# A change to a kernel

A Trainium2 kernel in raw Bass. Each change is traced through the code before it is run; then its result is given, and at the end why.

## The inputs

From the reference program:

~~~python
kernel_name = 'mk_conv_attn_hybrid_d2_conv_nchw128_r2_bd0cf8'
~~~

The reference program's inputs, by name, type and shape:

~~~text
x: float32 [16, 64, 56, 56]
L0_conv_w2: float32 [64, 64, 1, 3]
L0_conv_p6w: float32 [1, 64, 7, 1]
L0_conv_w7: float32 [64, 1, 1, 5]
L0_conv_w8: float32 [64, 1, 5, 5]
L0_conv_p9w: float32 [1, 1, 7, 64]
L1_attn_mask: bool [4, 2048]
L1_attn_wq_w: float32 [1024, 64]
L1_attn_wq_b: float32 [1024]
L1_attn_wk_w: float32 [1024, 64]
L1_attn_wk_b: float32 [1024]
L1_attn_wv_w: float32 [1024, 64]
L1_attn_wv_b: float32 [1024]
L1_attn_dense_w: float32 [64, 1024]
L1_attn_dense_b: float32 [64]
L1_ffn_gate_w: float32 [32, 64]
L1_ffn_gate_b: float32 [32]
L1_ffn_weight1: float32 [32, 65, 256]
L1_ffn_weight2: float32 [32, 257, 64]
~~~

## The kernel

This version passes the check below. Parts that the changes do not touch are left out, as marked.

~~~python
import math
import concourse.bass as bass
from concourse import mybir
from contextlib import ExitStack
F32, F16, BF16 = mybir.dt.float32, mybir.dt.float16, mybir.dt.bfloat16
ALU = mybir.AluOpType
ACT = mybir.ActivationFunctionType
AX = mybir.AxisListType
P = 128
IMAGES, C, H, W = 16, 64, 56, 56
S = H * W
PAIRS = IMAGES // 2
HEADS = 16
FEAT = HEADS * C
NCHUNK = FEAT // P
ROWS = 8
PIX = ROWS * W
NPIX = S // PIX
TILES = (S + P - 1) // P
LAST = S - (TILES - 1) * P
# ... lines 21 to 27 stand in the diff
PADH, PITCH = H + 8, W + 6
GSIZE = 4 + PADH * PITCH + 8
PADH2, PADW2 = H + 6, W + 4
SPLIT = PITCH // 2
# ... lines 32 to 34 left out
STRIP = 32
TURN = STRIP // 2
STRIPS = P // STRIP
# ... lines 38 to 50 left out
HALVES = (slice(0, C), slice(C, P))
CORR_SCALE = -1.0 / math.sqrt(S * 7 * C)
FIRST_TAPS = TAPS[:25 - DIAGONALS] + TAPS[25:]
FIRST_PIECES = len(FIRST_TAPS) * NG
STATS_TILE, MEAN_TILE, CENTRE_TILE, VAR_TILE, SPREAD_TILE, NORM_TILE = 3, 13, 13, 15, 16, 18
K_PIECES, FRONT_PIECES, Q_PIECES, DRAIN_PIECES = 1, PIECES, (1, 0, 0, 1), 1
# ... lines 57 to 67 stand in the diff
CONV_PARTS += [((H - ROWS, H - ROWS // 2), ROWS // 2)]
def slot_of_step(j, lag):
    return j >= lag and (j - lag) % 4 == 0 and (j - lag) // 4 < STEPS
def tile_rows(t):
    return LAST if t == TILES - 1 else P
class Signal:
    def __init__(self, sem, per_pair, setup=0, unit=1):
        self.sem, self.per, self.setup, self.unit = sem, per_pair, setup, unit
    def first(self, n):
        return self.sem, n * self.unit
    def at(self, pair, n):
        return self.sem, pair * (self.per * self.unit) + (self.setup + n) * self.unit
    def after(self, n):
# ... lines 81 to 87 stand in the diff
        def sb(name, shape, dtype=F32):
            return ctx.enter_context(nc.sbuf_tensor(name, shape, dtype))
        def signal(name, per_pair=0, setup=0, unit=1):
            return Signal(ctx.enter_context(nc.semaphore(name)), per_pair, setup, unit)
# ... lines 92 to 94 left out
        def g_window(row, col, rows):
# ... lines 96 to 98 left out
        QSIZE = NCHUNK * PIX
# ... lines 100 to 103 left out
        E = region[:, QSIZE:QSIZE + 2 * FEAT].rearrange("p (b f) -> p b f", b=2)
# ... lines 105 to 121 left out
        KK = [small[:, 2 * FEAT + i * NCHUNK * STRIP:2 * FEAT + (i + 1) * NCHUNK * STRIP]
              .rearrange("p (c m) -> p c m", m=STRIP) for i in range(2)]
        uhl = UHL[:, :, :, :].rearrange("p g s c -> p (g s c)")
        L2 = uhl.bitcast(F32)[0:C, 0:S]
        PRODUCT = [uhl.bitcast(F32)[:, i * 2 * PIX:(i + 1) * 2 * PIX] for i in range(3)]
        EQ = sb("EQ", [P, 2, 2, PIX])
        WKH, WKL, WQH, WQL = (sb(n, [P, FEAT], F16) for n in ("WKH", "WKL", "WQH", "WQL"))
        BD = sb("BD", [P, HEADS, P + 2])
        D7 = sb("D7", [P, C])
# ... lines 131 to 151 stand in the diff
        W7C = sb("W7C", [P, 5])
        DBC = sb("DBC", [P, 1])
        GBC = sb("GBC", [C, 1])
        NEG1 = sb("NEG1", [P, 1])
# ... lines 156 to 170 left out
        def back_uses(routing):
            uses = [("t3t", "C"), (("conv", 0), "A"), (("conv", 1), "B"), (("yt", 0), "C"), (("conv", 2), "A"),
# ... lines 173 to 176 left out
        def pair_uses(last):
            uses = []
            for k in range(KTILES):
                uses += [(("kp", k), "AB"[k % 2])]
                uses += [(("yt", YT_TILES.index(k)), "C")] if k in YT_TILES else []
                uses += [(("kv", 0, 0), "C")] if k == 2 else []
                if k in UTS_TILES:
                    uses += [(("uts", i, UTS_TILES.index(k)), "DE"[i]) for i in range(2)]
                uses += [("gmean", "E")] if k == MEAN_TILE and not last else []
                uses += [("gvar", "D")] if k == VAR_TILE and not last else []
                uses += [(("kv", 1, 0), "D"), (("kv", 1, 1), "E")] if k == TILES else []
            uses += [(("m", i, g), misc()) for i in range(2) for g in range(2)]
            for j in range(ALL_SLOTS):
# ... lines 190 to 200 stand in the diff
            return uses + ([(("wt", g), misc()) for g in range(2)] + [("pool", "D"), ("pool_turned", "E")] if last
                           else back_uses(True))
        final_uses = [("hid", "A")] + [(("eo", g), "BC"[g % 2]) for g in range(2)]
        final_uses += [(("add", q, n), "ABC"[(q * NPIX + n) % 3]) for q in range(PAIRS) for n in range(NPIX)]
# ... lines 205 to 210 left out
        for span, uses in spans.items():
# ... lines 212 to 221 left out
        class Here:
# ... lines 223 to 228 left out
            def area(self, key):
                return ps[order[self.span, key][0]]
            def room(self, key):
                a, n = order[self.span, key]
                return emptied_s[a].sem, self.value(a, n - 1 + spare[a])
            def filled(self, key):
                a, n = order[self.span, key]
                return filled_s[a].sem, self.value(a, n)
            def emptied(self, key):
                a, n = order[self.span, key]
                return emptied_s[a].sem, self.value(a, n + spare[a])
# ... lines 240 to 243 left out
            def fill(self, key):
                return filled_s[order[self.span, key][0]].sem, 1
            def empty(self, key):
                return emptied_s[order[self.span, key][0]].sem, 1
# ... lines 248 to 251 left out
        def passed(eng):
            eng.sem_inc(waits_passed.sem, 1)
# ... lines 254 to 273 left out
        u_split = signal("u_split", NG)
        ua_ready = signal("ua_ready", 2 * TILES)
        e_ready = signal("e_ready", 2 * TILES)
        kv_used = signal("kv_used", 2 * (TILES - 1))
# ... lines 278 to 285 stand in the diff
        exp_ready = signal("exp_ready", 2)
        w_ready = signal("w_ready", 1)
        w_stored = signal("w_stored", 1, setup=1, unit=16)
        w1_loaded = signal("w1_loaded", unit=16)
        w2_loaded = signal("w2_loaded", unit=16 * 3)
        o_stored = signal("o_stored", unit=16)
# ... lines 292 to 330 left out
        def _(sp):
# ... lines 332 to 345 left out
            sp.sem_inc(w_stored.sem, 16)
            for dst, src in loads:
                sp.dma_start(dst, src).then_inc(loaded.sem, 16)
            sp.dma_start(X, x_v[0:P, :]).then_inc(x_loaded.sem, 16)
            sp.wait_ge(*zeroed.first(1))
            for i in range(2):
                sp.dma_start(GWB[i * EXPERTS:(i + 1) * EXPERTS, i * C:(i + 1) * C],
                             gate_w).then_inc(loaded.sem, 16)
            assert len(loads) + 2 == loaded.unit // 16, len(loads)
            def pair_of_images(here):
                pair = here.pair
                for w in here.all_before():
                    sp.wait_ge(*w)
                    passed(sp)
                if here.span == "loop":
# ... lines 361 to 366 stand in the diff
                    sp.dma_start(t_keep[bass.ds(pair * P, P), :], Y[:, :]).then_inc(t_stored.sem, 16)
                    sp.wait_ge(*w_ready.at(pair, 1))
                    sp.dma_start(w_keep[bass.ds(pair * C, C), :], EW).then_inc(w_stored.sem, 16)
            with sp.Fori(0, PAIRS - 1) as pair:
# ... lines 371 to 373 left out
            def last_load(k):
                b, n = last_buffer(k)
                q = LAST_ORDER[k]
                sp.dma_start(LT[b], t_keep[q * P:(q + 1) * P, :]).then_inc(last_t[b - 1].sem, 16)
                if k == BACK:
                    sp.wait_ge(*end.emptied("hid"))
                sp.dma_start(LW[b], w_keep[q * C:(q + 1) * C, :]).then_inc(last_w[b - 1].sem, 16)
            sp.wait_ge(*t_stored.at(PAIRS - 1, 0))
            sp.wait_ge(*w_stored.at(PAIRS - 1, 0))
            last_load(1)
            for w in Here("last").all_emptied([("lg", g) for g in range(NG)]):
                sp.wait_ge(*w)
            last_load(2)
            sp.wait_ge(*w_ready.at(PAIRS - 1, 1))
            last_load(3)
            sp.wait_ge(*Here("last").emptied("pool_turned"))
# ... lines 390 to 395 left out
            for w in end.all_emptied([("eo", 0), ("eo", 1)]):
                sp.wait_ge(*w)
            sp.dma_start(o_keep, EO).then_inc(o_stored.sem, 16)
            sp.wait_ge(*o_stored.after(1))
            sp.wait_ge(*od_zeroed.after(1))
# ... lines 401 to 406 left out
            for k in range(PAIRS):
                b, n = last_buffer(k)
                q = LAST_ORDER[k]
                for w in end.all_emptied([("add", k, n) for n in range(NPIX)]):
                    sp.wait_ge(*w)
                sp.dma_start(out_v[q * P:(q + 1) * P, :], LT[b]).then_inc(last_out[b].sem, 16)
                if 2 <= k < PAIRS - BACK + 1:
                    last, turns = last_buffer(k - 1)
                    sp.wait_ge(*last_out[last].after(turns))
                    last_load(k - 1 + BACK)
            for b in range(1 + BACK):
                sp.wait_ge(*last_out[b].after(sum(last_buffer(k)[0] == b for k in range(PAIRS))))
        @block.gpsimd
# ... lines 420 to 426 stand in the diff
            pool.memset(ST[:, :, :, :], 1.0).then_inc(zeroed.sem, 1)
            pool.memset(arena[:, S:], 0.0)
            pool.memset(small[:, 2 * FEAT:], 0.0)
            for u in (region, un2):
# ... lines 431 to 433 left out
            def deviations(sums, std, pair, g, turn):
# ... lines 435 to 439 left out
                pool.tensor_tensor(out=ST[:, g % 2, 3, :], in0=ST[:, g % 2, 2, :], op=ALU.pow,
                                   in1=NEGH[:, 0:1].broadcast_to([P, 2 * GROUP])).then_inc(std.sem, 1)
            def group_norm(here):
                pool.wait_ge(*here.emptied("gvar"))
                pool.tensor_tensor(out=MV[:, 7:8], in0=MV[:, 6:7], in1=NEGH[:, 0:1], op=ALU.pow)\
                    .then_inc(gn_scale.sem, 1)
            def pair_of_images(here):
                pair = here.pair
                def tap_sum(m):
# ... lines 449 to 453 left out
                    pool.tensor_tensor(out=X[:, cut], in0=X[:, cut], in1=PRODUCT[m % 3],
                                       op=ALU.add).then_inc(pool_taps.sem, 1)
                for k in range(KTILES):
# ... lines 457 to 462 left out
                    pool.tensor_tensor(
                        out=UA[0:r, k % 3], op=ALU.mult,
                        in0=UN[1][0:r, 2 * t + i:2 * t + i + 1, :].broadcast_to([r, 2, C]),
                        in1=CS[0:r, t, :].unsqueeze(2).broadcast_to([r, 2, C]),
                    ).then_inc(ua_ready.sem, 1)
                    if k in STD_TILES:
                        deviations(ln1_sums, ln1_std, pair, STD_TILES.index(k), variance.at(pair, STD_TILES.index(k) - 1))
                    if here.span == "loop" and k == SPREAD_TILE:
# ... lines 471 to 498 stand in the diff
                        deviations(ln2_sums, ln2_std, pair, LN2_SLOTS[j - 5], variance.at(pair, 3 + LN2_SLOTS[j - 5]))
                deviations(ln2_sums, ln2_std, pair, NG - 1, variance.at(pair, 2 + NG))
                for g in range(2) if here.span == "loop" else ():
# ... lines 502 to 508 left out
            pool.wait_ge(*Here("last").emptied("pool_turned"))
            pool.memset(OD, 0.0).then_inc(od_zeroed.sem, 1)
        @block.scalar
        def _(act):
            act.wait_ge(*zeroed.first(1))
            act.wait_ge(*loaded.first(1))
            def front(here, groups):
                for g in groups:
                    key, (parts, rows) = ("t2", g), CONV_PARTS[g]
                    act.wait_ge(*here.filled(key))
# ... lines 519 to 523 left out
                    ins.then_inc(*here.empty(key))
            def tokens(here, which, g):
                key, (t, m) = ({1: "yt", 2: "yt2"}[which], g), GROUPS[g]
                act.wait_ge(*here.filled(key))
# ... lines 528 to 532 left out
                ins.then_inc(*here.empty(key))
# ... lines 534 to 538 left out
            def split_tokens(here, g):
                for i in range(2):
                    key, (t, m) = ("uts", i, g), GROUPS[g]
                    n = min(S - t * P, m * P)
                    act.wait_ge(*here.filled(key))
                    act.activation(UTS[i][:, t * P:t * P + n], here.area(key)[:, 0:512].bitcast(F16)[:, 0:n],
                                   ACT.Copy).then_inc(*here.empty(key))
            def routing_weights(here):
                for g in range(2):
                    key, m = ("wt", g), (16 if g == 0 else TILES - 16)
                    act.wait_ge(*here.filled(key))
# ... lines 550 to 554 left out
                    ins.then_inc(*here.empty(key))
            def columns(here):
                for g, (j, m) in enumerate(COLGROUPS):
                    key = ("ucol", g)
                    act.wait_ge(*here.filled(key))
                    act.activation(UCOL[0:HALFP, j:j + m, :],
                                   here.area(key)[0:HALFP, 0:m * P].rearrange("p (j c) -> p j c", c=P),
                                   ACT.Copy).then_inc(*here.empty(key))
# ... lines 563 to 588 left out
            def products_out(here, i):
                for b in range(1 + i):
                    key = ("kv", i, b)
                    wide = FEAT // (1 + i)
                    act.wait_ge(*here.filled(key))
                    act.activation(AT[i][:, b * wide:(b + 1) * wide], here.area(key)[:, 0:wide], ACT.Copy)\
                        .then_inc(*here.empty(key))
            def pair_of_images(here):
                pair = here.pair
                for k in range(KTILES):
                    r = tile_rows(k % TILES)
                    act.wait_ge(*here.filled(("kp", k)))
# ... lines 601 to 613 left out
                for j in range(ALL_SLOTS):
                    if j < SLOTS:
                        key = ("qp", *divmod(j, 4))
                        act.wait_ge(*here.filled(key))
# ... lines 618 to 628 left out
                for g, (t, m) in enumerate(GROUPS):
                    key, n = ("u2", g), min(S - t * P, m * P)
                    act.wait_ge(*here.filled(key))
                    act.activation(U2[:, t * P:t * P + n], here.area(key)[:, 0:n], ACT.Copy)\
                        .then_inc(*here.empty(key))
                for g in range(NG):
                    key = ("lg", g)
                    act.wait_ge(*here.filled(key))
# ... lines 637 to 639 left out
                    ins.then_inc(*here.empty(key))
# ... lines 641 to 654 left out
            act.wait_ge(*end.filled("hid"))
            act.activation(HID, end.area("hid")[:, :].rearrange("p (a e b) -> p a e b", a=2, b=IMAGES),
                           ACT.Gelu).then_inc(*end.empty("hid"))
        @block.vector
        def _(dve):
            links = [0]
            now = [vstep.first]
            def link(ins):
                links[0] += 1
                ins.then_inc(vstep.sem, 1)
                dve.wait_ge(*now[0](links[0]))
# ... lines 666 to 676 left out
            for k in range(3):
                for i in range(2):
                    half = slice(i * C, (i + 1) * C)
                    link(dve.tensor_copy(W2B[half, k, i, :], W2N[half, :, k]))
            dve.tensor_copy(IDH[:, :], IDN[:, :]).then_inc(prepared.sem, 1)
            link(dve.tensor_scalar(P9T[:, :, :], P9N, CORR_SCALE, None, ALU.mult))
            for half in HALVES:
                link(dve.tensor_scalar(D7[half, :], IDN[half, half], W7C[half, 2:3], None, ALU.mult))
                link(dve.tensor_tensor(
                    out=DIAG[half], op=ALU.mult,
# ... lines 687 to 701 stand in the diff
            link(dve.tensor_tensor(out=BOTH[:, :], in0=IDN[:, 0:C], in1=IDN[:, C:P], op=ALU.add))
            link(dve.tensor_copy(BD[:, :, P], IDN[:, C - 1:C].broadcast_to([P, HEADS])))
            link(dve.tensor_copy(BD[:, :, P + 1], IDN[:, P - 1:P].broadcast_to([P, HEADS])))
            start = Here("setup")
            for n, hi, lo in (("wk", WKH, WKL), ("wq", WQH, WQL)):
                dve.wait_ge(*start.filled(n))
                link(dve.tensor_copy(hi[:, :], start.area(n)[:, :]))
                dve.tensor_tensor(out=lo[:, :], in0=start.area(n)[:, :], in1=hi[:, :], op=ALU.subtract)\
                    .then_inc(*start.empty(n))
            dve.wait_ge(*start.filled("wd"))
            dve.tensor_copy(WDT, start.area("wd")[:, 0:NCHUNK * C].rearrange("p (c o) -> p c o", o=C))\
                .then_inc(*start.empty("wd"))
            dve.wait_ge(*start.filled("vd"))
# ... lines 715 to 720 left out
            ins.then_inc(*start.empty("vd"))
            dve.wait_ge(*start.filled("w2"))
            dve.tensor_copy(W2T[:, :, :], start.area("w2")[:, 0:3 * P].rearrange("p (k o) -> p k o", k=3))\
                .then_inc(*start.empty("w2"))
            dve.wait_ge(*start.filled("gw"))
            dve.tensor_copy(GWT[:, :], start.area("gw")[:, 0:C]).then_inc(*start.empty("gw"))
            dve.wait_ge(*zeroed.first(2))
            def group_norm(pair, n):
                if n == 0:
                    dve.wait_ge(*x_loaded.at(pair, 1))
                dve.bn_stats(out=BS[:, n, :], in_=X[:, n * PIX:(n + 1) * PIX]).then_inc(stats.sem, 1)
# ... lines 732 to 735 left out
            def group_norm_variance(here):
                dve.wait_ge(*here.filled("gmean"))
# ... lines 738 to 740 left out
                dve.tensor_tensor(out=MV[:, 5:6], in0=MV[:, 4:5], in1=MV[:, 1:2], op=ALU.add)\
                    .then_inc(*here.empty("gmean"))
            def group_norm_spread(here):
                dve.wait_ge(*here.filled("gvar"))
                dve.tensor_scalar(MV[:, 6:7], here.area("gvar")[:, 0:1], GN_EPS, None, ALU.add)\
                    .then_inc(*here.empty("gvar"))
            def group_norm_apply(pair):
                dve.wait_ge(*gn_scale.at(pair, 1))
                dve.tensor_scalar(g_window(4, 0, H), X.rearrange("p (h w) -> p h w", w=W),
                                  MV[:, 2:3], MV[:, 7:8], ALU.subtract, ALU.mult).then_inc(g_ready.sem, 1)
            piece = [0]
            def depthwise(here, pair, count, limit=PIECES):
                first = here.span == "setup"
                end = min(piece[0] + count, FIRST_PIECES if first else limit)
                for m in range(piece[0], end):
# ... lines 756 to 772 left out
                    rows = min(2 * ROWS, H - row)
                    if which == 8:
                        window, w = g_window(row + 2 * (k // 5), 2 * (k % 5) - 4, rows), W8C
                    else:
                        window, w = T2[:, row + 3:row + rows + 3, k:k + W], W7C
                        if k == 0:
                            dve.wait_ge(*here.emptied(("t2", g)))
                    chunk = X[:, row * W:(row + rows) * W].rearrange("p (h w) -> p h w", w=W)
                    dve.scalar_tensor_tensor(out=chunk, in0=window, scalar=w[:, k:k + 1], in1=chunk,
                                             op0=ALU.mult, op1=ALU.add).then_inc(taps_done.sem, 1)
                piece[0] = end
            def taps(here):
                dve.wait_ge(*here.filled("t3"))
# ... lines 786 to 792 left out
                dve.tensor_tensor(out=L10[:, 3, :], in0=L10[:, 3, :], in1=D7[:, :], op=ALU.add)\
                    .then_inc(*here.empty("t3"))
                dve.wait_ge(*here.filled("t3t"))
# ... lines 796 to 800 left out
                ins.then_inc(*here.empty("t3t"))
            def conv_residual(here, pair, g):
                key, (parts, rows) = ("conv", g), CONV_PARTS[g]
                dve.wait_ge(*here.filled(key))
# ... lines 805 to 813 left out
                ins.then_inc(*here.empty(key))
            def norm_part(here, which, sums, g, part):
# ... lines 816 to 818 left out
                if part == 0:
                    dve.wait_ge(*here.emptied(({1: "yt", 2: "yt2"}[which], g)))
# ... lines 821 to 866 left out
            def pool_sums(here):
                dve.wait_ge(*here.filled("pool"))
                dve.tensor_copy(OS[:, 1, 0:P], here.area("pool")[:, 0:P]).then_inc(*here.empty("pool"))
            def pooled(here):
                dve.wait_ge(*here.filled("pool_turned"))
# ... lines 872 to 875 left out
                ins.then_inc(*here.empty("pool_turned"))
# ... lines 877 to 901 left out
            def k_features(here, k):
# ... lines 903 to 908 left out
                dve.scalar_tensor_tensor(out=KT[0:r, k % 3], in0=E[0:r, k % 2], scalar=1.0,
                                         in1=here.area(key)[0:r, :], op0=ALU.min, op1=ALU.max)\
                    .then_inc(*here.empty(key))
            def head_matrices(here, i):
                for g in range(2):
                    key = ("m", i, g)
                    dve.wait_ge(*here.filled(key))
# ... lines 916 to 922 left out
                    ins.then_inc(*here.empty(key))
            def q_features(here, s, cc):
                n, key = 4 * s + cc, ("qp", s, cc)
                dve.wait_ge(*eq_ready.at(here.pair, n + 1))
                if s >= 3:
                    dve.wait_ge(*(here.filled(("out", s - 3)) if cc == 3
                                  else q_used.at(here.pair, 3 * (s - 3) + cc + 1)))
                dve.scalar_tensor_tensor(
                    out=Q[s % 3][:, 2 * cc:2 * cc + 2, :], in0=EQ[:, cc % 2], scalar=1.0,
# ... lines 932 to 943 stand in the diff
                dve.tensor_tensor(out=DS[:, :], in0=here.area(("den", s))[:, 0:PIX],
                                  in1=CST[:, n * PIX:(n + 1) * PIX], op=ALU.mult)\
# ... lines 946 to 957 stand in the diff
                dve.wait_ge(*here.filled(("out", s)))
                dve.tensor_tensor(out=OS[:, s % 2], in0=here.area(("out", s))[:, 0:PIX],
                                  in1=CST[:, n * PIX:(n + 1) * PIX], op=ALU.mult)\
                    .then_inc(*here.empty(("out", s)))
            def out_residual(here, n):
                cut = slice(n * PIX, (n + 1) * PIX)
                dve.wait_ge(*here.filled(("fold", n)))
                dve.scalar_tensor_tensor(out=Y[:, cut], in0=here.area(("fold", n))[:, 0:PIX],
                                         scalar=DBC[:, 0:1], in1=Y[:, cut], op0=ALU.add, op1=ALU.add)\
                    .then_inc(*here.empty(("fold", n)))
            def pair_of_images(here):
# ... lines 969 to 991 left out
                for j in range(ALL_SLOTS):
# ... lines 993 to 1009 left out
                    if j - 7 in LN2_SLOTS:
                        norm_scale(2, ln2_std, pair, LN2_SLOTS[j - 7]).then_inc(un2_ready.sem, 1)
# ... lines 1012 to 1042 left out
            for g in range(2):
                dve.wait_ge(*end.filled(("eo", g)))
                dve.tensor_copy(EO[:, 16 * g:16 * g + 16, :],
                                end.area(("eo", g))[0:IMAGES, :].rearrange("p (e o) -> p e o", o=C))\
                    .then_inc(*end.empty(("eo", g)))
            for k in range(PAIRS):
# ... lines 1049 to 1051 left out
                for n in range(NPIX):
                    key, cut = ("add", k, n), slice(n * PIX, (n + 1) * PIX)
                    dve.wait_ge(*end.filled(key))
                    dve.tensor_tensor(out=LT[b][:, cut], in0=end.area(key)[:, 0:PIX], in1=LT[b][:, cut],
                                      op=ALU.add).then_inc(*end.empty(key))
        @block.tensor
        def _(pe):
# ... lines 1059 to 1061 left out
            for m, (n, w) in enumerate((("wk", "k"), ("wq", "q"))):
# ... lines 1063 to 1066 left out
                ins.then_inc(*start.fill(n))
            for c in range(NCHUNK):
                ins = pe.transpose(start.area("wd")[:, c * C:(c + 1) * C], DN[:, c * P:(c + 1) * P], IDN[0:C, 0:C])
            ins.then_inc(*start.fill("wd"))
            pe.wait_ge(*prepared.first(4))
            pe.wait_ge(*start.emptied("wd"))
            pe.wait_ge(*start.room("vd"))
# ... lines 1074 to 1079 left out
            ins.then_inc(*start.fill("vd"))
            pe.wait_ge(*start.room("w2"))
# ... lines 1082 to 1168 left out
            def split_tokens(here, pair, g):
                pe.wait_ge(*u_split.at(pair, g + 1))
                for i in range(2):
                    key, (t, m) = ("uts", i, g), GROUPS[g]
                    pe.wait_ge(*here.room(key))
# ... lines 1174 to 1179 left out
                    ins.then_inc(*here.fill(key))
            def routing_weights(here):
                pe.wait_ge(*w_ready.at(here.pair, 1))
                for g in range(2):
                    key = ("wt", g)
                    pe.wait_ge(*here.room(key))
# ... lines 1186 to 1190 left out
                    ins.then_inc(*here.fill(key))
            def pool_tokens(here):
                for w in here.all_emptied([("wt", 0), ("wt", 1)]):
                    pe.wait_ge(*w)
                pe.wait_ge(*here.room("pool"))
# ... lines 1196 to 1200 left out
                ins.then_inc(*here.fill("pool"))
            def pool_turned(here):
                pe.wait_ge(*here.emptied("pool"))
                pe.wait_ge(*here.room("pool_turned"))
# ... lines 1205 to 1209 left out
                ins.then_inc(*here.fill("pool_turned"))
            def back(here, pair, routing):
# ... lines 1212 to 1214 left out
                for g in (0, 1):
                    pe.wait_ge(*here.emptied(("conv", g)))
# ... lines 1217 to 1227 left out
            def k_project(here, k):
# ... lines 1229 to 1233 left out
                pe.wait_ge(*here.room(key))
# ... lines 1235 to 1239 left out
                ins.then_inc(*here.fill(key))
            def k_products(here, k):
                i, t = divmod(k, TILES)
                r = tile_rows(t)
                if t == 0:
                    for b in range(1 + i):
                        pe.wait_ge(*here.room(("kv", i, b)))
                pe.wait_ge(*here.emptied(("kp", k)))
                pe.wait_ge(*ua_ready.at(here.pair, k + 1))
                for n in range(2):
# ... lines 1250 to 1254 left out
                    if t == TILES - 1 and (i or n):
                        ins.then_inc(*here.fill(("kv", i, n if i else 0)))
                if t < TILES - 1:
                    ins.then_inc(kv_used.sem, 1)
            def head_matrices(here, i):
                for b in range(1 + i):
                    pe.wait_ge(*here.emptied(("kv", i, b)))
                for g in range(2):
                    key = ("m", i, g)
                    pe.wait_ge(*here.room(key))
# ... lines 1265 to 1269 left out
                    ins.then_inc(*here.fill(key))
            def q_project(here, s, cc):
                n, i = divmod(s, 2)
                key = ("qp", s, cc)
                pe.wait_ge(*here.room(key))
# ... lines 1275 to 1279 left out
                ins.then_inc(*here.fill(key))
            def q_denominators(here, s, g):
                key, i = ("den", s), s % 2
                if g == 0:
                    pe.wait_ge(*here.room(key))
# ... lines 1285 to 1290 left out
                for j in range(STRIPS):
                    c = STRIPS * g + j
                    ins = pe.matmul(here.area(key)[j * STRIP:(j + 1) * STRIP, 0:PIX], KK[i][:, c, :],
                                    Q[s % 3][:, c, :], start=g == 0, stop=g == 1)
                if g == 1:
                    ins.then_inc(*here.fill(key))
            def q_sums(here, s):
# ... lines 1298 to 1325 stand in the diff
                if cc == 3:
                    ins.then_inc(*here.fill(key))
                else:
                    ins.then_inc(q_used.sem, 1)
            def q_fold(here, n):
                key = ("fold", n)
                pe.wait_ge(*here.emptied(("out", 2 * n + 1)))
                pe.wait_ge(*here.room(key))
# ... lines 1334 to 1336 left out
                ins.then_inc(*here.fill(key))
            def pair_of_images(here):
# ... lines 1339 to 1352 left out
                    if here.span == "loop" and k == VAR_TILE:
                        group_norm(here, pair + 1, "gvar")
                for i in range(2):
                    head_matrices(here, i)
# ... lines 1357 to 1364 stand in the diff
                        pe.wait_ge(*here.emptied(("fold", min(2 * LN2_SLOTS[j] + 1, NPIX - 1))))
                        to_tokens(here, 2, LN2_SLOTS[j])
                    if slot_of_step(j, SUM_LAG):
                        q_sums(here, (j - SUM_LAG) // 4)
                    if slot_of_step(j, DEN_LAG):
                        q_denominators(here, (j - DEN_LAG) // 4, 1)
# ... lines 1371 to 1378 left out
                for g, (t, m) in enumerate(GROUPS):
                    key = ("u2", g)
                    pe.wait_ge(*un2_ready.at(pair, g + 1))
                    pe.wait_ge(*here.room(key))
# ... lines 1383 to 1387 left out
                    ins.then_inc(*here.fill(key))
                for w in here.all_emptied([("u2", g) for g in range(NG)]):
                    pe.wait_ge(*w)
                for g in range(NG):
                    key = ("lg", g)
                    pe.wait_ge(*here.room(key))
# ... lines 1394 to 1396 left out
                    ins.then_inc(*here.fill(key))
# ... lines 1398 to 1413 left out
            pe.wait_ge(*end.room("hid"))
            pe.wait_ge(*Here("last").emptied("pool_turned"))
# ... lines 1416 to 1420 left out
            ins.then_inc(*end.fill("hid"))
            pe.wait_ge(*end.emptied("hid"))
            pe.wait_ge(*ones_ready.after(1))
            pe.wait_ge(*w2_loaded.after(1))
            for g in range(2):
                key = ("eo", g)
                pe.wait_ge(*end.room(key))
# ... lines 1428 to 1432 left out
                ins.then_inc(*end.fill(key))
            pe.wait_ge(*od_loaded.after(1))
            for k in range(PAIRS):
# ... lines 1436 to 1438 left out
                    pe.wait_ge(*last_w[source - 1].after(turns))
                for n in range(NPIX):
                    key = ("add", k, n)
                    pe.wait_ge(*end.room(key))
# ... lines 1443 to 1449 stand in the diff
        "L1_attn_wq_b", "L1_attn_wk_w", "L1_attn_wk_b", "L1_attn_wv_w", "L1_attn_wv_b", "L1_attn_dense_w",
        "L1_attn_dense_b", "L1_ffn_gate_w", "L1_ffn_gate_b", "L1_ffn_weight1", "L1_ffn_weight2"]
def shape_constants():
    import numpy as np
# ... lines 1454 to 1464 left out
def kernel(**inputs):
# ... lines 1466 to 1470 left out
    arrays, args = {}, []
# ... lines 1472 to 1474 left out
    for name, a in arrays.items():
        args.append(nc.dram_tensor(name, a.shape, mybir.dt.from_np(a.dtype), kind="ExternalInput").ap())
    args.append(nc.dram_tensor("out", (IMAGES, C, H, W), F32, kind="ExternalOutput").ap())
# ... lines 1478 to 1483 stand in the diff
~~~

## The check

Each version is built for the chip and then run in the instruction-level simulator with its race detector on. The run must end, and the outputs must be finite and agree with the reference within bounds. A version can fail by a data race, a semaphore race, a deadlock, NaN or inf, wrong values, a read of memory that it has not written, or a refusal by the build. The simulator fills memory that was never written with NaN and refuses most reads of bytes that still belong to an earlier tile.

## Change 1, to the kernel above

~~~diff
--- before.py
+++ after.py
@@ -21,7 +21,7 @@
 GROUP = 2 * PIX // P
 GROUPS = [(g, min(GROUP, TILES - g)) for g in range(0, TILES, GROUP)]
 NG = len(GROUPS)
-SUB = PIX // 2
+SUB = PIX // 4
 COLGROUP = 8
 STEPS = 2 * NPIX
 EXPERTS, HIDDEN = 32, 256
@@ -57,11 +57,11 @@
 PRODUCT_TILE, PRODUCT_SLOT, POOL_LAG = 20, 3, 4
 TILE_PRODUCTS = KTILES - PRODUCT_TILE
 SLOTS = 4 * STEPS
-DEN_LAG, SUM_LAG, RECIP_LAG, RB_LAG, OUT_LAG, PARTS_LAG, FOLD_LAG = 4, 5, 6, 8, 9, 13, 18
+DEN_LAG, SUM_LAG, RECIP_LAG, RB_LAG, OUT_LAG, PARTS_LAG, FOLD_LAG = 4, 5, 6, 10, 11, 15, 20
 FOLD_SLOTS = {8 * n + FOLD_LAG: n for n in range(NPIX)}
 FRONT_SLOTS = {SLOTS + s: g for g, s in enumerate((1, 3, 5, 7))}
-LN2_SLOTS = {27: 0, 43: 1, 59: 2, 67: 3}
-ALL_SLOTS = 68
+LN2_SLOTS = {29: 0, 45: 1, 61: 2, 69: 3}
+ALL_SLOTS = 70
 BACK = 4
 LN_EPS, GN_EPS, DEN_EPS = 1e-5, 1e-5, 1e-5
 CONV_PARTS = [((2 * g * ROWS, (2 * g + 1) * ROWS), ROWS) for g in range(NG - 1)]
@@ -81,7 +81,7 @@
         return self.sem, (self.setup + PAIRS * self.per + n) * self.unit
 def program(nc, x, w2, p6w, w7, w8, p9w, wq_w, wq_b, wk_w, wk_b, wv_w, wv_b, dense_w, dense_b,
             gate_w, gate_b, weight1, weight2, ident_c, avg_c, cst_c, cs_c,
-            out, t_keep, w_keep, o_keep):
+            out, t_keep, w_keep, o_keep, r_keep):
     ctx = ExitStack()
     with ctx:
         ctx.enter_context(nc.allow_non_contiguous_dma(reason="small weights"))
@@ -131,21 +131,20 @@
         W2T = sb("W2T", [P, 3, P])
         P9T = sb("P9T", [P, 7, C])
         L10 = sb("L10", [P, 7, C])
-        SELB = sb("SELB", [96, 2, HEADS, C], BF16)
+        RB = sb("RB", [P, 4, 2 * PIX])
         CST = sb("CST", [P, S])
         CS = sb("CS", [P, TILES, 2])
         IDN = sb("IDN", [P, P])
         IDH = sb("IDH", [P, P], F16)
         AVG = sb("AVG", [P, P])
-        SEL = sb("SEL", [P, 2, 3, 2, HEADS])
+        SEL = sb("SEL", [P, STRIP])
         FOLD = sb("FOLD", [P, C])
         GWT = sb("GWT", [P, C])
         BOTH = sb("BOTH", [P, C])
         UA = sb("UA", [P, 3, 2, C])
         DS = sb("DS", [P, PIX])
         OS = sb("OS", [P, 2, PIX])
-        RR = sb("RR", [96, 3, SUB])
-        RS3 = sb("RS3", [96, 2, SUB], BF16)
+        RR = sb("RR", [P, 2, SUB])
         PT = sb("PT", [C + 1, EXPERTS, IMAGES])
         P6 = sb("P6", [P, 7])
         W8C = sb("W8C", [P, 25])
@@ -190,11 +189,10 @@
                 uses += [(("qp", *divmod(j, 4)), "AB"[j % 2])] if j < SLOTS else []
                 uses += [(("fold", FOLD_SLOTS[j]), "E")] if j in FOLD_SLOTS else []
                 uses += [(("yt2", LN2_SLOTS[j]), "A")] if j in LN2_SLOTS else []
-                uses += [(("rb", *divmod(j - RB_LAG, 4)), "C")] if 0 <= j - RB_LAG < SLOTS else []
                 uses += [(("dsum", (j - SUM_LAG) // 4), "E")] if slot_of_step(j, SUM_LAG) else []
                 uses += [(("den", (j - 2) // 4), "E")] if slot_of_step(j, 2) else []
                 uses += [(("t2", FRONT_SLOTS[j]), "AB"[FRONT_SLOTS[j] % 2])] if j in FRONT_SLOTS and not last else []
-                uses += [(("out", (j - OUT_LAG) // 4), "D")] if slot_of_step(j, OUT_LAG) else []
+                uses += [(("out", (j - OUT_LAG) // 4), "DC"[(j - OUT_LAG) // 4 % 2])] if slot_of_step(j, OUT_LAG) else []
             uses += [] if last else correlation_uses()
             uses += [(("u2", g), misc()) for g in range(NG)]
             uses += [(("lg", g), misc()) for g in range(NG)]
@@ -278,8 +276,9 @@
         q_used = signal("q_used", 3 * STEPS)
         eq_ready = signal("eq_ready", 4 * STEPS)
         recip_ready = signal("recip_ready", STEPS)
-        gstep = signal("gstep", 3 * STEPS)
-        split_ready = signal("split_ready", STEPS)
+        recip_stored = signal("recip_stored", STEPS, unit=16 * STRIPS)
+        spread_loaded = [signal(f"spread_loaded{h}", STEPS, unit=16 * 2) for h in range(2)]
+        scaled = signal("scaled", 4 * STEPS)
         t_stored = signal("t_stored", 1, unit=16)
         lmax_ready = signal("lmax_ready", 1)
         l2_ready = signal("l2_ready", 1)
@@ -361,6 +360,24 @@
                     sp.dma_start(X, x_v[bass.ds((pair + 1) * P, P), :]).then_inc(x_loaded.sem, 16)
                 else:
                     sp.dma_start(W1S, weight1.rearrange("e d h -> d e h")).then_inc(w1_loaded.sem, 16)
+                for s in range(STEPS):
+                    sp.wait_ge(*recip_ready.at(pair, s + 1))
+                    passed(sp)
+                    for q in range(STRIPS):
+                        sp.dma_start(r_keep[HEADS * (s % 2):HEADS * (s % 2 + 1), q * SUB:(q + 1) * SUB],
+                                     RR[q * STRIP:q * STRIP + HEADS, 1]).then_inc(recip_stored.sem, 16)
+                    sp.wait_ge(*recip_stored.at(pair, s + 1))
+                    passed(sp)
+                    for h in range(2):
+                        if s >= 1:
+                            sp.wait_ge(*scaled.at(pair, 4 * (s - 1) + 2 * h + 2))
+                            passed(sp)
+                        for i in range(2):
+                            at = HEADS * (s % 2) + 8 * h + i
+                            sp.dma_start(RB[HALVES[i], 2 * h:2 * h + 2, :].rearrange("p b (c n) -> p (b c) n", n=PIX),
+                                         bass.AP(r_keep.tensor, r_keep.offset + at * PIX,
+                                                 [[0, C], [2 * PIX, 4], [1, PIX]]))\
+                                .then_inc(spread_loaded[h].sem, 16)
                 sp.wait_ge(*here.emptied(("fold", NPIX - 1)))
                 passed(sp)
                 if here.span == "loop":
@@ -420,7 +437,7 @@
         def _(pool):
             pool.memset(W2B, 0.0)
             pool.memset(GWB, 0.0)
-            pool.memset(SEL[:, :, :, :, :], 0.0)
+            pool.memset(SEL[:, :], 0.0)
             pool.memset(NEG1[:, :], -1.0)
             pool.memset(NEGH[:, :], -0.5)
             pool.memset(BD[:, :, :], 0.0)
@@ -471,28 +488,7 @@
                         group_norm(here)
                     if here.span == "loop" and k >= PRODUCT_TILE:
                         tap_sum(k - PRODUCT_TILE)
-                def split(s):
-                    pool.wait_ge(*recip_ready.at(pair, s + 1))
-                    if s >= 2:
-                        pool.wait_ge(*here.filled(("rb", s - 2, 3)))
-                    passed(pool)
-                    parts = RS3[:, s % 2]
-                    pool.tensor_copy(parts, RR[:, 1]).then_inc(gstep.sem, 1)
-                    pool.wait_ge(*gstep.at(pair, 3 * s + 1))
-                    pool.tensor_tensor(out=RR[:, 2], in0=RR[:, 1], in1=parts,
-                                       op=ALU.subtract).then_inc(gstep.sem, 1)
-                    pool.wait_ge(*gstep.at(pair, 3 * s + 2))
-                    passed(pool)
-                    pool.tensor_copy(parts[32:64], RR[32:64, 2])
-                    pool.tensor_copy(parts[64:96], RR[64:96, 2]).then_inc(gstep.sem, 1)
-                    pool.wait_ge(*gstep.at(pair, 3 * s + 3))
-                    pool.tensor_tensor(out=parts[64:96], in0=RR[64:96, 2], in1=parts[64:96],
-                                       op=ALU.subtract).then_inc(split_ready.sem, 1)
-                    pool.wait_ge(*split_ready.at(pair, s + 1))
-                    passed(pool)
                 for j in range(ALL_SLOTS):
-                    if slot_of_step(j, RECIP_LAG + 1):
-                        split((j - RECIP_LAG - 1) // 4)
                     if here.span == "loop" and POOL_LAG <= j < POOL_LAG + POOL_PIECES - TILE_PRODUCTS:
                         tap_sum(TILE_PRODUCTS + j - POOL_LAG)
                     if j - 5 in LN2_SLOTS:
@@ -687,15 +683,8 @@
                     in0=IDN[half, half].unsqueeze(1).broadcast_to([C, DIAGONALS, C]),
                     in1=W8C[half, 25 - DIAGONALS:].unsqueeze(2).broadcast_to([C, DIAGONALS, C])))
             rows_of_heads = IDN[:, :].rearrange("p (c a g h) -> p a g c h", a=2, g=TURN // 2, h=2)
-            for m in range(3):
-                rows = slice(32 * m, 32 * m + 32)
-                for j in range(2):
-                    at = 32 * m + HEADS * j
-                    link(dve.tensor_copy(SELB[rows, j], IDN[rows, at:at + HEADS].unsqueeze(2)
-                                         .broadcast_to([32, HEADS, C])))
-                    link(dve.tensor_tensor(out=SEL[:, j, m, j, :].rearrange("p (g c h) -> p g c h", g=2, h=2),
-                                           in0=rows_of_heads[:, 0, 0:2], in1=rows_of_heads[:, 1, 0:2],
-                                           op=ALU.add))
+            link(dve.tensor_tensor(out=SEL[:, 0:HEADS].rearrange("p (g c h) -> p g c h", g=2, h=2),
+                                   in0=rows_of_heads[:, 0, 0:2], in1=rows_of_heads[:, 1, 0:2], op=ALU.add))
             turns = IDN[:, :].rearrange("p (j a r) -> p j a r", a=2, r=TURN)
             link(dve.tensor_tensor(out=FOLD[:, :].rearrange("p (j r) -> p j r", r=TURN),
                                    in0=turns[:, :, 0], in1=turns[:, :, 1], op=ALU.add))
@@ -932,12 +921,10 @@
                     in1=here.area(key)[:, :].rearrange("p (c n) -> p c n", c=2)[:, :, 0:PIX],
                     op0=ALU.min, op1=ALU.max).then_inc(*here.empty(key))
             def q_scale(here, s, cc):
-                key = ("rb", s, cc)
                 q = Q[s % 3][:, 2 * cc:2 * cc + 2, :]
-                dve.wait_ge(*here.filled(key))
+                dve.wait_ge(*spread_loaded[cc // 2].at(here.pair, s + 1))
                 dve.tensor_tensor(out=q, in0=q, op=ALU.mult,
-                                  in1=here.area(key)[:, :].rearrange("p (c n) -> p c n", c=2)[:, :, 0:PIX])\
-                    .then_inc(*here.empty(key))
+                                  in1=RB[:, cc].rearrange("p (c n) -> p c n", c=2)).then_inc(scaled.sem, 1)
             def den_parts(here, s):
                 n = s // 2
                 dve.wait_ge(*here.filled(("den", s)))
@@ -946,12 +933,12 @@
                     .then_inc(*here.empty(("den", s)))
             def den_guard(here, s):
                 dve.wait_ge(*here.filled(("dsum", s)))
-                dve.tensor_scalar(RR[:, 0], here.area(("dsum", s))[0:96, 0:SUB], DEN_EPS, None, ALU.add)\
+                dve.tensor_scalar(RR[:, 0], here.area(("dsum", s))[:, 0:SUB], DEN_EPS, None, ALU.add)\
                     .then_inc(*here.empty(("dsum", s)))
             def den_reciprocal(here, s):
                 dve.wait_ge(*here.emptied(("dsum", s)))
                 if s >= 1:
-                    dve.wait_ge(*split_ready.at(here.pair, s))
+                    dve.wait_ge(*recip_stored.at(here.pair, s))
                 dve.reciprocal(RR[:, 1], RR[:, 0]).then_inc(recip_ready.sem, 1)
             def out_parts(here, s):
                 n = s // 2
@@ -1298,28 +1285,15 @@
                 key = ("dsum", s)
                 pe.wait_ge(*here.emptied(("den", s)))
                 pe.wait_ge(*here.room(key))
-                for j in range(2):
-                    ins = pe.matmul(here.area(key)[0:96, 0:SUB],
-                                    SEL[:, j].rearrange("p m d h -> p (m d h)"),
-                                    DS[:, j * SUB:(j + 1) * SUB], start=j == 0, stop=j == 1)
-                ins.then_inc(*here.fill(key))
-            def q_broadcast(here, s, cc):
-                key = ("rb", s, cc)
-                pe.wait_ge(*split_ready.at(here.pair, s + 1))
-                pe.wait_ge(*here.room(key))
-                for a in range(2):
-                    c = 2 * cc + a
-                    for j in range(2):
-                        at = a * 512 + j * SUB
-                        ins = pe.matmul(here.area(key)[:, at:at + SUB],
-                                        SELB[:, j, 2 * c:2 * c + 2, :].rearrange("p h c -> p (h c)"),
-                                        RS3[:, s % 2], start=True, stop=True)
+                for q in range(STRIPS):
+                    ins = pe.matmul(here.area(key)[q * STRIP:(q + 1) * STRIP, 0:SUB], SEL[:, :],
+                                    DS[:, q * SUB:(q + 1) * SUB], start=True, stop=True)
                 ins.then_inc(*here.fill(key))
             def q_output(here, s, cc):
                 key, i = ("out", s), s % 2
                 if cc == 0:
                     pe.wait_ge(*here.room(key))
-                pe.wait_ge(*here.emptied(("rb", s, cc)))
+                pe.wait_ge(*scaled.at(here.pair, 4 * s + cc + 1))
                 for c in (2 * cc, 2 * cc + 1):
                     ins = pe.matmul(here.area(key)[:, 0:PIX], MW[i][:, c, :], Q[s % 3][:, c, :],
                                     start=c == 0, stop=c == NCHUNK - 1)
@@ -1357,8 +1331,6 @@
                 for j in range(ALL_SLOTS):
                     if j < SLOTS:
                         q_project(here, *divmod(j, 4))
-                    if 0 <= j - RB_LAG < SLOTS:
-                        q_broadcast(here, *divmod(j - RB_LAG, 4))
                     if j in FOLD_SLOTS:
                         q_fold(here, FOLD_SLOTS[j])
                     if j in LN2_SLOTS:
@@ -1443,7 +1415,7 @@
                     pe.matmul(end.area(key)[:, 0:PIX], OD[:, LAST_ORDER[k], :],
                               LFULL[b][:, n * PIX:(n + 1) * PIX], start=True, stop=True)\
                         .then_inc(*end.fill(key))
-VSETUP = 61
+VSETUP = 50
 VLOOP = 44
 LOW = -3.0e38
 _INS = ["x", "L0_conv_w2", "L0_conv_p6w", "L0_conv_w7", "L0_conv_w8", "L0_conv_p9w", "L1_attn_wq_w",
@@ -1478,6 +1450,7 @@
     args.append(nc.dram_tensor("t_keep", (IMAGES * C, S), F32, kind="Internal").ap())
     args.append(nc.dram_tensor("w_keep", (IMAGES * EXPERTS, S), F32, kind="Internal").ap())
     args.append(nc.dram_tensor("o_keep", (IMAGES, EXPERTS, C), F32, kind="Internal").ap())
+    args.append(nc.dram_tensor("r_keep", (2 * HEADS, PIX), F32, kind="Internal").ap())
     program(nc, *args)
     r = run_bass_kernel_spmd(nc, [arrays], core_ids=[0])
     return r.results[0]["out"]
~~~

### Trace

1. The diff, hunk by hunk.
- SUB goes from 224 to 112.
- RB_LAG, OUT_LAG, PARTS_LAG and FOLD_LAG become 10, 11, 15 and 20. LN2_SLOTS moves to 29, 45, 61, 69 and ALL_SLOTS to 70.
- `program` takes `r_keep`, a DRAM scratch of (32, 448).
- SELB and RS3 go; RB [P,4,896] arrives; SEL and RR change shape.
- PSUM uses: `rb` leaves area C, and `out` alternates D and C.
- Semaphores: gstep and split_ready go; recip_stored, spread_loaded[2] and scaled arrive.
- SP gains a store of reciprocals and broadcast loads per step.
- Pool: SEL memset changes and `split` goes.
- DVE: setup links change, and so do q_scale, den_guard and den_reciprocal.
- PE: q_sums is four strip matmuls, q_broadcast goes, and q_output waits on scaled. VSETUP is 50.

2. Constants. H=W=56 gives S=3136, PIX=448, NPIX=7, STEPS=14, SLOTS=56. The removed links are 3*2*2=12 and one is added, so 61-12+1=50, which matches VSETUP. FOLD_SLOTS is 8n+20: 20, 28, 36, 44, 52, 60, 68. The last fold, at slot 68, lies inside ALL_SLOTS=70, and yt2 group 3 at slot 69 follows it.

3. Is the new q_sums well formed? Strip q writes partitions 32q to 32q+31, columns 0:112, from `DS[:, q * SUB:(q + 1) * SUB]`; q=3 reads 336:448, the end of DS. SEL is [128,32], zeroed by Pool, then columns 0:16 are written by DVE. All 128 rows of dsum are therefore written before den_guard reads `[:, 0:SUB]`. Output start partitions are 0, 32, 64, 96, the column tile positions that the Trainium skill's TensorE page allows. Each matmul starts and stops in its own quadrant, so no `start` clears another's group. This closes.

4. Does the DRAM layout match? Step s stores `RR[q*STRIP:q*STRIP+HEADS, 1]`, 16 heads by 112 pixels, into rows 16*(s%2) on, columns 112q on. Four strips fill 16 x 448. The load starts at row 16*(s%2)+8h+i and steps two rows four times. For s=13, h=1, i=1 the rows are 25, 27, 29, 31, inside 32. The destination is 64 partitions by four chunks of 448. Bounds close.

5. Does the load see the stored bytes? The DMA page of the Trainium skill says that two DMAs on one queue are unordered and only the full count shows that data landed. Here four stores add 64, recip_stored has unit 64, and `sp.wait_ge(*recip_stored.at(pair, s + 1))` stands before the loads. Each spread_loaded[h] gets 2*16=32 per step, unit 32, and q_scale waits for all of it. For s>=1 the reload of half h waits scaled at 4(s-1)+2h+2: for s=1, h=0 that is 2, after cc=0 and 1; h=1 gives 4. This closes. RR row 1 is rewritten only after recip_stored for s steps. For the first step of the next pair, earlier q_scale waits already imply the last store was passed by SP.

6. Space. RB adds 14336 bytes per partition. SELB frees 4096, SEL 768-128=640, RR 2688-896=1792, RS3 896. Net growth is 6912 bytes. Many allocations are in left out lines, so the total cannot be formed and no verdict rests on it.

7. The PSUM use order of area E. Three kinds share it in the slot loop, listed per slot in the order fold, dsum, den:
- den(s) at slot 4s+2, from `slot_of_step(j, 2)`;
- dsum(s) at slot 4s+5;
- fold(n) at slot 8n+FOLD_LAG.
Before the change fold(0) was at slot 18, listed ahead of den(4) of the same slot. The sequence was dsum(3) at 17, fold(0) at 18, den(4) at 18, dsum(4) at 21.
After it the sequence is dsum(3) at 17, den(4) at 18, fold(0) at 20, dsum(4) at 21. So fold(0) now directly follows den(4) in area E.

8. Does PE close den(4) before it asks for fold(0)? den is filled only under `if g == 1: ins.then_inc(*here.fill(key))`. That call is `if slot_of_step(j, DEN_LAG): q_denominators(here, (j - DEN_LAG) // 4, 1)` with DEN_LAG=4, hence slot 4s+4. For s=4 that is slot 20, the very slot of fold(0).

9. Order inside slot 20 on PE, from the printed lines: q_project(5, 0); then `if j in FOLD_SLOTS: q_fold(here, FOLD_SLOTS[j])`; then LN2 (20 is not in it); then q_sums, which does not fire since (20-5)%4=3; then q_denominators(4, 1). The fold is issued first.

10. What does q_fold(0) wait for? `pe.wait_ge(*here.emptied(("out", 1)))`, then `pe.wait_ge(*here.room(key))`. `room` returns `self.value(a, n - 1 + spare[a])` on `emptied_s[a]`, that is, every earlier use of E emptied. With n the rank of fold(0), use n-1 is den(4). Its emptying is the DVE instruction in den_parts, behind `dve.wait_ge(*here.filled(("den", s)))` with s=4. That fill comes from q_denominators(4, 1), which PE reaches only after q_fold(0). PE waits for DVE, and DVE waits for a matmul later in PE's own stream.

11. Can anything else raise the count? The emptied semaphore of E is raised once per use, and the uses after fold(0) need PE to pass it. Could the out(1) wait stop PE sooner? out(1) closes at slot 4*1+11+3=18 and needs scaled(8), which needs den(1), long closed, so that wait is met. The place of the half with g==0 is in left out lines, but it does not matter: the fill is in the half with g==1, whose place is printed. In the old version at slot 18 the second half of den(3) had run at slot 16 and dsum(3) at 17, so the room wait of fold(0) could be met.

12. Remaining places. Area E has the same clash at every fold whose slot opens a den: slot 28 with den(6), up to slot 52 with den(12). At slot 61 area A now holds both yt2(2) and t2(2); uses list yt2 first, while ACT's order there is left out. `out` alternating D and C has `room` before each first matmul, and q_fold waits for the out of both steps through 2n+1 in DVE order. Slot 20 of the first pair comes before slot 61 in any case.

13. Weighing. The store and reload path through r_keep, the SEL strips and the link count close. The fold lag moved by 2 slots and put fold(0) between the opening of den(4) and its second half, in a single PSUM area. That circular wait is certain on every schedule, since it follows from PE's program order. Space is the only other open point and cannot be summed. The forecast is a deadlock at slot 20 of the first pair of images.

Verdict before the run: it deadlocks (chance of passing: 3 in 100).

### Result

The version deadlocked.

~~~text
DeadlockException: Deadlock detected!
simulate(): machine quiescent with 17 timeline(s) still parked — deadlock:
  Core 0: ACT waits for PE, PE waits for ACT.
  The program has branches, so an instruction said to be still to come may never run.
  Core 0: ACT is stuck at I-2261 (Activation, kernel.py:614): ps_B_filled (Sem101) is 44 and must be >= 45. PE I-6342 (Matmult, kernel.py:1225) adds 1 on each pass of its loop, and PE is stuck in that loop at I-7446; 140 more instructions would add to it.
  Core 0: PE is stuck at I-7446 (Matmult, kernel.py:1309): ps_E_emptied (Sem109) is 15 and must be >= 16. ACT I-1757 (Activation, kernel.py:540) adds 1 on each pass of its loop, and ACT is stuck in that loop at I-2261; 82 more instructions would add to it.
  Core 0: SP is stuck at I-204 (EventSemaphore, just b
~~~

## Trying a fix

Steps 9 and 10 found it: PE I-7446 needs ps_E_emptied 16 and sees 15, the missing use being den(4), which PE closes only after fold(0). ACT I-2261, short of ps_B_filled 45, waits behind PE. The message is cut at SP I-204.

~~~diff
--- before.py
+++ after.py
@@ -58,9 +58,9 @@
 TILE_PRODUCTS = KTILES - PRODUCT_TILE
 SLOTS = 4 * STEPS
-DEN_LAG, SUM_LAG, RECIP_LAG, RB_LAG, OUT_LAG, PARTS_LAG, FOLD_LAG = 4, 5, 6, 10, 11, 15, 20
+DEN_LAG, SUM_LAG, RECIP_LAG, RB_LAG, OUT_LAG, PARTS_LAG, FOLD_LAG = 4, 5, 6, 10, 11, 15, 22
 FOLD_SLOTS = {8 * n + FOLD_LAG: n for n in range(NPIX)}
 FRONT_SLOTS = {SLOTS + s: g for g, s in enumerate((1, 3, 5, 7))}
-LN2_SLOTS = {29: 0, 45: 1, 61: 2, 69: 3}
-ALL_SLOTS = 70
+LN2_SLOTS = {31: 0, 47: 1, 63: 2, 71: 3}
+ALL_SLOTS = 72
 BACK = 4
 LN_EPS, GN_EPS, DEN_EPS = 1e-5, 1e-5, 1e-5
@@ -943,4 +943,6 @@
             def out_parts(here, s):
                 n = s // 2
+                if s >= 2 and s % 2 == 0:
+                    dve.wait_ge(*here.filled(("fold", s // 2 - 1)))
                 dve.wait_ge(*here.filled(("out", s)))
                 dve.tensor_tensor(out=OS[:, s % 2], in0=here.area(("out", s))[:, 0:PIX],
~~~

At lag 22 each fold follows a closed den and its dsum and precedes the next den, the passing kernel's order. Folds end at 70, so yt2 moves to 31, 47, 63, 71. The added fold wait protects OS from out_parts(2n+2), now one slot after the fold. Left-out slot placements in ACT and DVE, and a hidden fault in the DRAM path, remain the risks. Chance of passing: 70 in 100.

The patched version passed the check.

With the message, the pass bears out that the fold's place in area E was the fault, and in the simulator nothing else fails in the patched version; it was not run on a chip. The patch also moves `yt2` and adds a wait, so the pass does not show that change 1 had no second fault there. The patch cures it. It gives up two slots: folds, `yt2` and the loop's end come later. Relative to the passing kernel folds 0 to 4 stand one den later: fold 0 lies between `dsum` 4 and `den` 5, not between `dsum` 3 and `den` 4. Folds 5 and 6, at slots 62 and 70, have no den after them, and fold 6 follows fold 5 directly. The added wait in `out_parts` was not tested alone; DVE's slot for the residual is left out, so it may be more order than needed.

## Why change 1 failed

The rule comes from the code: `room` waits until every earlier use of the area is emptied, so PE must have issued the previous use's fill before it waits. At the old lag of 18 the fold was listed ahead of `den` 4, straight after `dsum` 3 of slot 17, and this protected it. These are real semaphore waits in PE's own stream, so a chip would hang too (not run).

The trace in hindsight. Steps 8 to 11 decided it and hold. Step 12 is false in "every fold whose slot opens a den": dens open at 4s+2, while folds at 20, 28 up to 52 share the slot of the second half, 4s+4, of `den` 4, 6 up to 12. The indices given there are right. Step 13 is false in "Space is the only other open point", since step 12 had left ACT's order at slot 61 open. Its doubt about ACT's order of `yt2` and `t2` in area A at slot 61 stays open, since the patched version moves `yt2` 2 to slot 63. That version keeps the `r_keep` path and the buffers, so its pass settles that path in the simulator, and also the space sum left open in step 6. It shows nothing of that path on a chip.

To carry over. When a lag constant moves a use within a shared PSUM area, list the area's uses again. For every use whose predecessor changed, check that PE issues the predecessor's fill before it waits for room for that use, including the order of calls inside one slot.
